# A change to a kernel

A Trainium2 kernel in raw Bass. Each change is traced through the code before it is run; then its result is given, and at the end why.

## The inputs

From the reference program:

~~~python
kernel_name = 'mk_metaformer_d1_conv_nhwc256_r2_303303'
~~~

The reference program's inputs, by name, type and shape:

~~~text
x: float32 [1, 64, 128, 128]
L0_conv_ln_w: float32 [64, 128, 128]
L0_conv_ln_b: float32 [64, 128, 128]
L0_conv_wq: float32 [128, 64]
L0_conv_wk: float32 [128, 64]
L0_conv_wv: float32 [128, 64]
L0_conv_wb: float32 [4, 64]
L0_conv_wg_w: float32 [128, 64]
L0_conv_wg_b: float32 [128]
L0_conv_wrep_w: float32 [64, 128]
L0_conv_wrep_b: float32 [64]
L0_ffn_Wg: float32 [128, 8]
L0_ffn_bg: float32 [8]
L0_ffn_W1: float32 [8, 128, 512]
L0_ffn_b1: float32 [8, 512]
L0_ffn_W2: float32 [8, 512, 128]
L0_ffn_b2: float32 [8, 128]
~~~

## The kernel

This version passes the check below. Parts that the changes do not touch are left out, as marked.

~~~python
from contextlib import ExitStack
import concourse.bass as bass
from concourse import mybir
P = 128
F32 = mybir.dt.float32
F32R = mybir.dt.float32r
F16 = mybir.dt.float16
I32 = mybir.dt.int32
ALU = mybir.AluOpType
ACT = mybir.ActivationFunctionType
AX_X = mybir.AxisListType.X
RSQRT_SEED = float(0x5F3759DF)
BIG = 3.0e38
class Chain:
    def __init__(self, engine, sem):
        self.engine, self.sem, self.count = engine, sem, 0
    def link(self, instruction):
        self.count += 1
        instruction.then_inc(self.sem, 1)
        self.engine.wait_ge(self.sem, self.count)
def wait(engine, sem, value):
    if isinstance(value, int) and value <= 0:
        return
    engine.wait_ge(sem, value)
def rsqrt(nc, chain, y, v, a, b):
    seed_bits = a.bitcast(I32)
    chain.link(nc.vector.tensor_scalar(seed_bits, v.bitcast(I32), 1, None, ALU.arith_shift_right))
    chain.link(nc.vector.tensor_scalar(y.bitcast(I32), seed_bits, -1.0, RSQRT_SEED, ALU.mult, ALU.add))
    for _ in range(3):
        chain.link(nc.vector.tensor_tensor(a, y, y, ALU.mult))
        chain.link(nc.vector.scalar_tensor_tensor(b, a, -0.5, v, ALU.mult, ALU.mult))
        chain.link(nc.vector.scalar_tensor_tensor(y, b, 1.5, y, ALU.add, ALU.mult))
def build(nc, x, ln_w, ln_b, wq, wk, wv, wb, wg_w, wg_b, wrep_w, wrep_b, Wg, bg, W1, b1, W2, b2, out):
    _, C, H, W = x.shape
    NH = wb.shape[0]
    HC = wq.shape[0]
    D = HC // NH
    HALF = H // 2
    R = 4
    UNITS = H // R
    NQ = R * W
    ROWSTATS = 6
    CH = 4
    CR = HALF // CH
    E, _, HID = W1.shape
    HB = HID // P
    TOKENS = C * H
    TILE = 256
    SLOT_TILES = TOKENS // TILE + E - 1
    TILES = 2 * SLOT_TILES
    ROW = W + 4
    IN_BUFS = 8
    YO_BUFS = 4
    B2_ROWS = 33
    WPIECE = E * HID // UNITS
    assert W == P and H == P and 2 * C == P and HC == P and UNITS % 2 == 0
    with ExitStack() as ctx:
        def sb(name, shape, dt=F32):
            return ctx.enter_context(nc.sbuf_tensor(name, shape, dt))
        def psum(name, shape=(P, 512), dt=F32):
            return ctx.enter_context(nc.psum_tensor(name, list(shape), dt))
        def sem(name):
            return ctx.enter_context(nc.semaphore(name))
# ... lines 64 to 102 left out
        before = sb("before", [P, P])
# ... lines 104 to 122 left out
        def sba(name, shape, dt=F32):
            return attention_memory.enter_context(nc.sbuf_tensor(name, shape, dt))
# ... lines 125 to 139 left out
        L = [sba(f"L{p}", [P, NH, R, P]) for p in range(2)]
# ... lines 141 to 152 left out
        w4 = og[0]
        ogT = sba("ogT", [P, NQ])
        attention_memory.close()
        def sbm(name, shape, dt=F32):
            return ctx.enter_context(nc.sbuf_tensor(name, shape, dt))
# ... lines 158 to 185 left out
        routed = [nc.dram_tensor(f"routed{k}", [SLOT_TILES * TILE, ROW], F32, kind="Internal").ap() for k in range(2)]
        expert_out = [nc.dram_tensor(f"expert_out{k}", [TOKENS + SLOT_TILES * TILE, W], F32, kind="Internal").ap() for k in range(2)]
        S = [psum(f"S{h}") for h in range(NH)]
        PT = [psum(f"PT{i}") for i in range(2)]
        A = psum("A")
        B = psum("B")
        AB = [A, B]
# ... lines 193 to 234 left out
        og_ready = sem("og_ready")
        ogt_full = sem("ogt_full")
        ogt_ready = sem("ogt_ready")
        oproj_done = sem("oproj_done")
        ffn_in = sem("ffn_in")
        small_in = sem("small_in")
# ... lines 241 to 283 left out
        LEAD = 8
        def chunk(c):
            return slice(c * CR, (c + 1) * CR)
        block = ctx.enter_context(nc.Block())
        FIRST = 6
        LAST = UNITS + 4
        def attention_steps(step, engine):
            for s in range(FIRST):
                step(s, s % 2)
            with engine.Fori(FIRST // 2, UNITS // 2) as g:
                step(2 * g, 0)
                step(2 * g + 1, 1)
            for s in range(UNITS, LAST):
                step(s, s % 2)
        def unit(s, p, delay, operation, *args):
            u = s - delay
            if not isinstance(u, int) or 0 <= u < UNITS:
                operation(u, (p + delay) % 2, *args)
        def rows(u, p):
            if isinstance(u, int):
                return slice((u // 2) * R, (u // 2) * R + R)
            g0 = (u - p) * (R // 2)
            return bass.ds(g0, R)
        BODY = 8
        LOOPS = (5, 45, 77)
# ... lines 309 to 323 left out
        def tile_stages(s):
            if not isinstance(s, int):
                return True, True, True, True
            return s + 1 < TILES, 0 <= s < TILES, 1 <= s <= TILES, s >= 2
        def tile_at(t):
            return slice(t, t + 1) if isinstance(t, int) else bass.ds(t, 1)
        def sent_count(b, t):
            return 32 * ((t - b) // YO_BUFS + 1) if t >= b else 0
        def expert_of(engine, table, t, step):
            return engine.value_load(table[0:1, tile_at(t)], min_val=0, max_val=(E - 1) * step)
        GROUPS = HALF // R
        def pool_rows(g):
            return 1 + g % 2
        def row_statistics(first, stop):
            for i in range(first, stop):
                last = nc.vector.bn_stats(rowstat[:, i, :], xt[:, i, :])
            return last
        def row_scales(chain, k, eps):
            me, ve = rowstat[:, k, 1], rowstat[:, k, 2]
            mo, vo = rowstat[:, k, 4], rowstat[:, k, 5]
            chain.link(nc.vector.tensor_tensor(mean[:, k], me, mo, ALU.add))
            chain.link(nc.vector.tensor_scalar(mean[:, k], mean[:, k], 0.5, None, ALU.mult))
            chain.link(nc.vector.tensor_tensor(tmp_a[:, k], me, mo, ALU.subtract))
            chain.link(nc.vector.scalar_tensor_tensor(tmp_a[:, k], tmp_a[:, k], 0.25, tmp_a[:, k], ALU.mult, ALU.mult))
            chain.link(nc.vector.tensor_tensor(tmp_b[:, k], ve, vo, ALU.add))
            chain.link(nc.vector.scalar_tensor_tensor(var[:, k], tmp_b[:, k], 1.0 / W, tmp_a[:, k], ALU.mult, ALU.add))
            chain.link(nc.vector.tensor_scalar(rstd2[:, k], var[:, k], eps, None, ALU.add))
            rsqrt(nc, chain, rstd[:, k], rstd2[:, k], tmp_a[:, k], tmp_b[:, k])
        def power_of_two(chain, scale, square, bits, bits2):
            chain.link(nc.vector.tensor_scalar(bits, square.bitcast(I32), 23, None, ALU.arith_shift_right))
            chain.link(nc.vector.tensor_scalar(bits2, bits, -125.0, None, ALU.add))
            chain.link(nc.vector.tensor_scalar(bits, bits2, 1, None, ALU.arith_shift_right))
            chain.link(nc.vector.tensor_scalar(bits2, bits, -1.0, 141.0, ALU.mult, ALU.add))
            chain.link(nc.vector.tensor_scalar(scale.bitcast(I32), bits2, 23, None, ALU.arith_shift_left))
        @block.sync
        def _(sp):
# ... lines 360 to 401 left out
            def sent_through(t):
                for b in range(YO_BUFS):
                    wait(sp, y_sent[b], sent_count(b, t))
            def load_rows(t):
                slot, n = divmod(t, SLOT_TILES)
                wait(sp, y_sent[t % YO_BUFS], sent_count(t % YO_BUFS, t - IN_BUFS))
                sp.dma_start(rows_in[t % IN_BUFS], routed_v[slot][n]).then_inc(rows_loaded[t % IN_BUFS], 16)
            LATER = SLOT_TILES + IN_BUFS
# ... lines 410 to 435 left out
        def _(pool):
# ... lines 437 to 464 left out
            def copy_x1(u, p):
                if p == 0:
                    wait(pool, xs_ready, u)
                    nc.gpsimd.tensor_copy(xf[:].rearrange("p (r w) -> p r w", w=W), x1[:, rows(u, 0), :]).then_inc(xf_ready, 1)
            def low_x(u, p):
                hi = slice(p * C, (p + 1) * C)
                lo = slice((1 - p) * C, (2 - p) * C)
                pool.wait_ge(xs_high, u + 1)
                wait(pool, og_ready, 2 * (u - 2))
                nc.gpsimd.tensor_tensor(xs[p][lo], xf[hi], xs[p][hi], ALU.subtract).then_inc(xs_ready, 1)
            def gate(u, p, half):
                pool.wait_ge(norm_done, 2 * u + half + 1)
                if half == 0:
                    wait(pool, ogt_full, u - 1)
                    pool.wait_ge(xs_ready, min(u + 3, UNITS) if isinstance(u, int) else u + 3)
                k = slice(2 * half, 2 * half + 2)
                nc.gpsimd.tensor_tensor(og[p][:, k, :], gt[p][:, k, :], on[half][:], ALU.mult).then_inc(og_part, 1)
                pool.wait_ge(og_part, 2 * u + half + 1)
                nc.gpsimd.tensor_tensor(og[p][:, k, :], og[p][:, k, :], on[half][:], ALU.add).then_inc(og_ready, 1)
            def step(s, p):
                unit(s, p, 0, copy_x1)
                unit(s, p, 3, gate, 0)
                unit(s, p, 3, gate, 1)
                unit(s, p, 0, low_x)
# ... lines 489 to 495 left out
                last.then_inc(xn_pooled, 1)
            pool.wait_ge(xn_pooled, GROUPS)
            pool.wait_ge(blanked, 96)
            def scatter_rows(k, i):
                pool.indirect_dma_start(routed[k], bass.IndirectOffsetOnAxis(ap=pos[k][:, i:i + 1], axis=0),
                                        pay[:, i, :], None).then_inc(scattered[k], 16)
            def send_rows(t):
                pool.wait_ge(y_ready, t + 1)
                if t + 2 < TILES:
                    pool.wait_ge(h_full, 2 * (t + 2) + 1)
                for k in range(2):
                    pool.indirect_dma_start(
                        expert_out[t // SLOT_TILES],
                        bass.IndirectOffsetOnAxis(ap=row_place[t % IN_BUFS][:, k, W + 1:W + 2], axis=0),
                        yo[t % YO_BUFS][:, k, :], None).then_inc(y_sent[t % YO_BUFS], 16)
            pool.wait_ge(meta_ready, 1)
            for i in range(HALF):
                scatter_rows(0, i)
            pool.wait_ge(meta_ready, 2)
            due = [LEAD + (HALF - LEAD) * t // (SLOT_TILES - 8) for t in range(SLOT_TILES)]
            for t in range(SLOT_TILES):
                for i in range(due[t - 1] if t else 0, min(HALF, due[t])):
                    scatter_rows(1, i)
                send_rows(t)
            for t in range(SLOT_TILES, TILES):
                send_rows(t)
        @block.scalar
        def _(act):
            for c in range(CH):
                if c >= 2:
                    act.wait_ge(lnw_used, c - 1)
                for f in range(2):
                    act.dma_start(lnw_sb[f * C:(f + 1) * C, c % 2], lwv[f, :, chunk(c), :]).then_inc(lnw_in[c % 2], 16)
                if c < 2:
                    for f in range(2):
                        act.dma_start(lnb_sb[f * C:(f + 1) * C, c % 2], lbv[f, :, chunk(c), :]).then_inc(lnb_in[c % 2], 16)
            chain = Chain(act, act_step)
            act.wait_ge(w_in, 12 * 16)
            nc.scalar.activation(wrep_ordered[:].rearrange("o (h c) -> o h c", h=NH),
                                 wrep_raw[:].rearrange("o (c h) -> o h c", h=NH), ACT.Copy).then_inc(wrep_reordered, 1)
            for n in range(3):
                chain.link(nc.scalar.activation(square_junk[:, 0:C], wraw[:, n, 0, :], ACT.Square,
                                                accum_out=sums[:, n:n + 1]))
            for c in range(2, CH):
                act.wait_ge(lnw_used, c + 1)
                for f in range(2):
                    act.dma_start(lnb_at[c][f * C:(f + 1) * C], lbv[f, :, chunk(c), :]).then_inc(lnb_in[c % 2], 16)
            for c in range(CH):
                act.wait_ge(x1_ready, c + 1)
                for k in range(2 if c < CH // 2 else 0):
                    last = nc.scalar.activation(square_junk.rearrange("p (r w) -> p r w", w=W),
                                                x1[:, c * CR + k * CR // 2:c * CR + (k + 1) * CR // 2, :],
                                                ACT.Square, accum_out=xsq[:, 2 * c + k:2 * c + k + 1])
                    if c == CH // 2 - 1 and k == 1:
                        last.then_inc(squares_ready, 1)
                    else:
                        chain.link(last)
                for n in range(c * (CR // R), (c + 1) * (CR // R)):
                    act.wait_ge(bias_done, n + 1)
                    nc.scalar.activation(bias_rows[:, n * NQ:(n + 1) * NQ], S[n % 4][0:2 * NH, :], ACT.Copy).then_inc(bias_copied, 1)
            def high_x(u, p):
                act.wait_ge(xf_ready, (u - p) // 2 + 1)
                wait(act, vg_full, 2 * (u - 1))
                hi = slice(p * C, (p + 1) * C)
                nc.scalar.activation(xs[p][hi], xf[hi], ACT.Copy).then_inc(xs_high, 1)
            def copy_qk(u, p, n):
                act.wait_ge(qk_full, 2 * u + n + 1)
                if n == 0:
                    wait(act, s_full, 2 * (u - 1))
                nc.scalar.activation(qk[n][p][:], A[:], ACT.Copy).then_inc(qk_ready, 1)
            def gate_and_high_v(u, p, half):
                act.wait_ge(vg_full, 2 * u + half + 1)
                wait(act, og_ready, 2 * (u - 2) + half + 1)
                av = A[:].rearrange("p (r s c) -> p r s c", r=2, s=2)
                nc.scalar.activation(gt[p][:, 2 * half:2 * half + 2, :], av[:, :, 1, :], ACT.Tanh, scale=0.5)
                nc.scalar.activation(vh[p][:, 2 * half:2 * half + 2, :, 0:D],
                                     av[:, :, 0, :].rearrange("p r (h d) -> p r h d", d=D), ACT.Copy).then_inc(vg_high, 1)
            def high_p(u, p, i):
                act.wait_ge(pt_full, 4 * u + i + 1)
                wait(act, pv_done, 4 * u + i - 1)
                nc.scalar.activation(ph[i % 2][:], PT[i % 2][:], ACT.Copy).then_inc(ph_ready, 1)
            def exponentials(u, p, h):
                act.wait_ge(logits_ready, 4 * u + h + 1)
                for i in range(R):
                    last = nc.scalar.activation(L[p][:, h, i, :], L[p][:, h, i, :], ACT.Exp, scale=-1.0,
                                                bias=lmin[p][:, h * R + i:h * R + i + 1])
                last.then_inc(exp_done, 1)
            def copy_og(u, p):
                act.wait_ge(ogt_full, u + 1)
                wait(act, oproj_done, u)
                nc.scalar.activation(ogT[:], B[:], ACT.Copy).then_inc(ogt_ready, 1)
            def step(s, p):
                unit(s, p, 2, exponentials, 3)
                unit(s, p, 1, gate_and_high_v, 0)
                unit(s, p, 2, high_p, 0)
                unit(s, p, 0, high_x)
                unit(s, p, 2, high_p, 1)
                unit(s, p, 1, gate_and_high_v, 1)
                unit(s, p, 1, exponentials, 0)
                unit(s, p, 0, copy_qk, 0)
                unit(s, p, 1, exponentials, 1)
                unit(s, p, 0, copy_qk, 1)
                unit(s, p, 2, high_p, 2)
                unit(s, p, 2, high_p, 3)
                unit(s, p, 3, copy_og)
                unit(s, p, 1, exponentials, 2)
            attention_steps(step, act)
            for g in range(GROUPS):
                act.wait_ge(stage_T, g + 1)
                wait(act, lg_full, g - 1)
                nc.scalar.activation(xnT[g % 2], PT[g % 2][:], ACT.Copy).then_inc(xnT_ready, 1)
            act.wait_ge(gap_ready, 1)
            nc.scalar.activation(gate_e[:], key[:], ACT.Exp).then_inc(gate_exp, 1)
            act.wait_ge(ffn_in, 32)
            act.wait_ge(res_done, UNITS)
            for n in range(2):
                raw = w_raw[n][:].rearrange("p a r w -> p (a r w)")
                last = nc.scalar.activation(w_h[n][:].rearrange("p e b d -> p (e b d)"), raw, ACT.Square,
                                            accum_out=wsq[:, n:n + 1])
                if n == 0:
                    chain.link(last)
                else:
                    last.then_inc(wsq_ready, 1)
            act.wait_ge(hscale_ready, 1)
            for n in range(2):
                nc.scalar.activation(w_h[n][:].rearrange("p e b d -> p (e b d)"), w_raw[n][:].rearrange("p a r w -> p (a r w)"),
                                     ACT.Copy, scale=hscale[:, n:n + 1]).then_inc(w_high, 1)
            def tile_step(s, m, _=None):
                tokens, first, second, weighting = tile_stages(s)
                q = m % 2
                if tokens:
                    t, p = s + 1, 1 - q
                    act.wait_ge(fxT_full, t + 1)
                    nc.scalar.activation(fx_h[p][:], AB[p][:, 0:TILE], ACT.Copy).then_inc(fx_high, 1)
                if first:
                    t, p = s, q
                    e = expert_of(act, b1_at, s, HB)
                    for pair in range(2):
                        act.wait_ge(h_full, 2 * t + pair + 1)
                        for k in range(2):
                            b = 2 * pair + k
                            last = nc.scalar.activation(hf[p][:, b, :], S[2 * p + pair][:, k * TILE:(k + 1) * TILE], ACT.Gelu,
                                                        scale=inv_hscale[:, 0:1], bias=b1_flat[:, bass.ds(e + b, 1)])
                        last.then_inc(gelu_done, 1)
                if weighting:
                    t, p, b = s - 2, q, (m - 2) % YO_BUFS
                    wait(act, y_sent[b], sent_count(b, t - YO_BUFS) if isinstance(t, int) else (t - b) * (32 // YO_BUFS))
                    act.wait_ge(y_full, t + 1)
                    for k in range(2):
                        last = nc.scalar.activation(yo[b][:, k, :], PT[p][:, k * P:(k + 1) * P], ACT.Copy,
                                                    scale=rows_in[(m - 2) % IN_BUFS][:, k, W:W + 1])
                    last.then_inc(y_ready, 1)
            act.wait_ge(table_ready, 2)
            act.wait_ge(small_in, 16 * (E + 4))
            tile_steps(act, tile_step)
        @block.vector
        def _(dve):
            chain = Chain(dve, dve_step)
            for c in range(CH):
                loaded = range(c, c + 1) if c < CH - 2 else range(c, CH) if c == CH - 2 else range(0)
                for n in loaded:
                    dve.wait_ge(x_in[n], 32)
                    last = row_statistics(n * CR, (n + 1) * CR)
                if loaded:
                    chain.link(last)
                    row_scales(chain, slice(loaded[0] * CR, (loaded[-1] + 1) * CR), 1e-6)
                k = chunk(c)
                for i in range(c * CR, (c + 1) * CR):
                    last = nc.vector.tensor_scalar(x1[:, i, :], xt[:, i, :], mean[:, i:i + 1], rstd[:, i:i + 1],
                                                   ALU.subtract, ALU.mult)
                chain.link(last)
                dve.wait_ge(lnw_in[c % 2], 32 * (c // 2 + 1))
                nc.vector.tensor_tensor(x1[:, k, :], x1[:, k, :], lnw_sb[:, c % 2], ALU.mult).then_inc(lnw_used, 1)
            chain.link(nc.vector.tensor_tensor(tmp_a[:], rstd[:], rstd[:], ALU.mult))
            chain.link(nc.vector.tensor_tensor(tmp_b[:], tmp_a[:], var[:], ALU.mult))
            nc.vector.tensor_reduce(gstat[:, 0:1], tmp_b[:], AX_X, ALU.add).then_inc(rowvar_ready, 1)
            dve.wait_ge(const_ready, 1)
            dve.wait_ge(w_in, 12 * 16)
            chain.link(nc.vector.tensor_copy(bg_f[0:1, :], bgrow[:]))
            chain.link(nc.vector.tensor_copy(bg_h[:], bg_f[:]))
            chain.link(nc.vector.tensor_tensor(bg_l[:], bg_f[:], bg_h[:], ALU.subtract))
            chain.link(nc.vector.tensor_copy(ones_r[:], ones[:]))
            dve.wait_ge(rowvar_summed, 1)
            chain.link(nc.vector.tensor_scalar(gstat[:, 1:2], B[:, 0:1], 1.0 / (P * HALF), 1e-5, ALU.mult, ALU.add))
            rsqrt(nc, chain, grstd[:], gstat[:, 1:2], gtmp[:, 0:1], gtmp2[:, 0:1])
            dve.wait_ge(lnw_used, CH)
            for c in range(CH):
                k = chunk(c)
                dve.wait_ge(lnb_in[c % 2], 32 * (c // 2 + 1))
                nc.vector.scalar_tensor_tensor(x1[:, k, :], x1[:, k, :], grstd[:, 0:1], lnb_at[c],
                                               ALU.mult, ALU.add).then_inc(x1_ready, 1)
            dve.wait_ge(x1_ready, CH)
            for k in range(CH, 2 * CH):
                half = x1[:, k * CR // 2:(k + 1) * CR // 2, :].rearrange("p r w -> p (r w)")
                chain.link(nc.vector.tensor_tensor_reduce(
                    dve_square_junk, half, half, scale=1.0, scalar=0.0, op0=ALU.mult, op1=ALU.add,
                    accum_out=xsq[:, k:k + 1]))
            dve.wait_ge(squares_ready, 1)
            nc.vector.tensor_reduce(sums[:, 3:4], xsq[:], AX_X, ALU.add).then_inc(sums_ready, 1)
            dve.wait_ge(squares_summed, 1)
            chain.link(nc.vector.tensor_copy(gstat[:, 0:4], B[:, 0:4]))
            chain.link(nc.vector.tensor_scalar(gstat[:, 4:7], gstat[:, 0:3], gstat[:, 3:4], 1e-30, ALU.mult, ALU.max))
            power_of_two(chain, scales[:, 0:3], gstat[:, 4:7], ebits[:, 0:3], ebits2[:, 0:3])
            chain.link(nc.vector.reciprocal(inv_scales[:, 0:3], scales[:, 0:3]))
            chain.link(nc.vector.tensor_scalar(bias_scale[:], scales[:, 0:1], scales[:, 1:2], float(D) ** 0.5, ALU.mult, ALU.mult))
            chain.link(nc.vector.tensor_scalar(logit_scale[:], inv_scales[:, 0:1], inv_scales[:, 1:2], -float(D) ** -0.5, ALU.mult, ALU.mult))
            dve.wait_ge(w_transposed, 1)
            for n in range(3):
                last = nc.vector.tensor_scalar(w4[:, n, :], PT[0][:, n * P:(n + 1) * P], scales[:, n:n + 1], None, ALU.mult)
            chain.link(nc.vector.tensor_copy(w4[:, 3, :], PT[0][:, 3 * P:4 * P]))
            chain.link(nc.vector.tensor_copy(w4h[:], w4[:]))
            for f in range(2):
                k = slice(f * C, (f + 1) * C)
                last = nc.vector.tensor_tensor(w4l[k, f], w4[k], w4h[k], ALU.subtract)
            chain.link(last)
            dve.wait_ge(wrep_transposed, 1)
            for f in range(2):
                last = nc.vector.tensor_scalar(wrepT[:, f * C:(f + 1) * C], PT[1][:, 0:C], inv_scales[:, 2:3], 0.5, ALU.mult, ALU.mult)
            chain.link(last)
            nc.vector.tensor_copy(turn[0][:], scales[:, 0:1]).then_inc(weights_ready, 1)
            def low_v(u, p, half):
                dve.wait_ge(vg_high, 2 * u + half + 1)
                av = A[:].rearrange("p (r s c) -> p r s c", r=2, s=2)
                nc.vector.tensor_tensor(vl[p][:, 2 * half:2 * half + 2, :, 0:D],
                                        av[:, :, 0, :].rearrange("p r (h d) -> p r h d", d=D),
                                        vh[p][:, 2 * half:2 * half + 2, :, 0:D], ALU.subtract).then_inc(vg_low, 1)
            def low_p(u, p, i):
                dve.wait_ge(ph_ready, 4 * u + i + 1)
                nc.vector.tensor_tensor(pl[i % 2][:], PT[i % 2][:], ph[i % 2][:], ALU.subtract).then_inc(pl_ready, 1)
            def logits(u, p, h):
                if h % 2 == 0:
                    dve.wait_ge(s_full, 2 * u + h // 2 + 1)
                    if h == 0:
                        wait(dve, pt_full, 4 * (u - 1))
                    if h == 0 and isinstance(u, int) and u == 0:
                        dve.wait_ge(bias_in, 2 * 2 * NH * 16)
                        chain.link(nc.vector.tensor_scalar(biasN[:], biasN[:], bias_scale[:, 0:1], None, ALU.mult))
                    nc.vector.memset(turn[h // 2][:], 0.0)
                for i in range(R):
                    last = nc.vector.tensor_tensor_reduce(
                        out=L[p][:, h, i, :], in0=S[h][:, i * P:(i + 1) * P], in1=biasN[:, h, :],
                        scale=logit_scale[:, 0:1], scalar=BIG, op0=ALU.add, op1=ALU.min,
                        accum_out=lmin[p][:, h * R + i:h * R + i + 1])
                last.then_inc(logits_ready, 1)
            def normalise(u, p, half):
                dve.wait_ge(pv_done, 4 * u + 2 * half + 2)
                ov = B[:, 0:2 * NH * (D + 1)].rearrange("p (r h d) -> p r h d", r=2, h=NH)
                wait(dve, og_ready, 2 * u + half - 1)
                nc.vector.reciprocal(rden[half][:], ov[:, :, :, D]).then_inc(rden_ready, 1)
                dve.wait_ge(rden_ready, 2 * u + half + 1)
                nc.vector.tensor_tensor(on[half][:].rearrange("p r (h d) -> p r h d", d=D), ov[:, :, :, 0:D],
                                        rden[half][:].unsqueeze(3).broadcast_to([P, 2, NH, D]), ALU.mult).then_inc(norm_done, 1)
            def residual(u, p):
                dve.wait_ge(oproj_done, u + 1)
                k = slice(p * C, (p + 1) * C)
                dst = xt[k, rows(u, p), :].rearrange("p r w -> p (r w)")
                nc.vector.scalar_tensor_tensor(dst, B[k, :], brep[k, 0:1], dst, ALU.add, ALU.add).then_inc(res_done, 1)
            def step(s, p):
                unit(s, p, 1, logits, 1)
                unit(s, p, 4, residual)
                unit(s, p, 2, low_p, 0)
                unit(s, p, 2, low_p, 1)
                unit(s, p, 1, low_v, 1)
                unit(s, p, 1, logits, 2)
                unit(s, p, 1, logits, 3)
                unit(s, p, 2, normalise, 0)
                unit(s, p, 2, low_p, 2)
                unit(s, p, 2, low_p, 3)
                unit(s, p, 0, logits, 0)
                unit(s, p, 2, normalise, 1)
                unit(s, p, 0, low_v, 0)
            def step_and_statistics(s, p):
                step(s, p)
                if isinstance(s, int) and UNITS <= s <= UNITS + 1:
                    complete = (s - 3) // 2 * R
                    dve.wait_ge(res_done, s - 3)
                    row_statistics(24 * (s - UNITS), min(24 * (s - UNITS + 1), complete))
            attention_steps(step_and_statistics, dve)
            row_statistics(48, HALF - R)
            dve.wait_ge(res_done, UNITS)
            chain.count = 0
            chain.sem = dve_step2
            chain.link(nc.vector.memset(pay[:, :, W + 2:ROW], 0.0))
            chain.link(row_statistics(HALF - R, HALF))
            row_scales(chain, slice(0, HALF), 1e-5)
            nc.vector.tensor_copy(gtmp[:, 0:1], rstd[:, 0:1]).then_inc(rows_scaled, 1)
            for g in range(GROUPS):
                for i in range(g * R, (g + 1) * R - pool_rows(g)):
                    last = nc.vector.tensor_scalar(pay[:, i, 0:W], xt[:, i, :], mean[:, i:i + 1], rstd[:, i:i + 1],
                                                   ALU.subtract, ALU.mult)
                last.then_inc(xn_ready, 1)
            dve.wait_ge(bgate_spread, 1)
            chain.link(nc.vector.tensor_copy(bgate_all[:], B[:, E:2 * E]))
            dve.wait_ge(lg_full, GROUPS)
            dve.wait_ge(const_ready, 1)
            rows_e = [P, HALF, E]
            spread = lambda v: v.unsqueeze(2).broadcast_to(rows_e)
            chain.link(nc.vector.tensor_tensor(lg[:], S[2][:].rearrange("p (i e) -> p i e", e=E),
                                                bgate_all[:].unsqueeze(1).broadcast_to(rows_e), ALU.add))
            for k in range(2):
                chain.link(nc.vector.tensor_reduce(top[k][:], lg[:], AX_X, ALU.max))
                chain.link(nc.vector.tensor_tensor(r_a[:], lg[:], spread(top[k][:]), ALU.is_equal))
                chain.link(nc.vector.tensor_tensor(r_b[:], r_a[:], order8[:].unsqueeze(1).broadcast_to(rows_e), ALU.mult))
                chain.link(nc.vector.tensor_reduce(key[:], r_b[:], AX_X, ALU.max))
                chain.link(nc.vector.tensor_tensor(oh[k][:], r_b[:], spread(key[:]), ALU.is_equal))
                if k == 0:
                    chain.link(nc.vector.scalar_tensor_tensor(lg[:], oh[0][:], -BIG, lg[:], ALU.mult, ALU.add))
            nc.vector.tensor_tensor(key[:], top[1][:], top[0][:], ALU.subtract).then_inc(gap_ready, 1)
            def route(k):
                src, dst, other = oh[k], r_b, picked
                step_rows = 1
                while step_rows < HALF:
                    nc.vector.tensor_copy(dst[:, 0:step_rows, :], src[:, 0:step_rows, :])
                    chain.link(nc.vector.tensor_tensor(dst[:, step_rows:, :], src[:, step_rows:, :], src[:, 0:HALF - step_rows, :], ALU.add))
                    src, dst, other = dst, other, dst
                    step_rows *= 2
                assert src is picked
                nc.vector.tensor_tensor(r_b[:], picked[:], oh[k][:], ALU.subtract).then_inc(totals_ready, 1)
                dve.wait_ge(totals_ready, k + 1)
                dve.wait_ge(totals_summed, 2 * k + 2)
                chain.link(nc.vector.tensor_copy(counts[:], B[:, 0:2 * E]))
                tf, tg, th = tiles_f
                chain.link(nc.vector.tensor_scalar(tiles_i[:], counts[:, E:2 * E], float(TILE - 1), None, ALU.add))
                chain.link(nc.vector.tensor_scalar(tiles_j[:], tiles_i[:], TILE.bit_length() - 1, None, ALU.arith_shift_right))
                chain.link(nc.vector.tensor_copy(tf[:], tiles_j[:]))
                a, b = tf, tg
                for d in (1, 2, 4):
                    nc.vector.tensor_copy(b[:, 0:d], a[:, 0:d])
                    chain.link(nc.vector.tensor_tensor(b[:, d:], a[:, d:], a[:, 0:E - d], ALU.add))
                    a, b = b, (th if a is tf else a)
                inclusive = a
                chain.link(nc.vector.tensor_tensor(first_row[:], inclusive[:], tf[:], ALU.subtract))
                chain.link(nc.vector.scalar_tensor_tensor(first_row2[:], first_row[:], float(TILE), counts[:, 0:E], ALU.mult, ALU.add))
                chain.link(nc.vector.tensor_tensor(r_b[:], r_b[:], first_row2[:].unsqueeze(1).broadcast_to(rows_e), ALU.add))
                chain.link(nc.vector.tensor_tensor(r_a[:], r_b[:], oh[k][:], ALU.mult))
                chain.link(nc.vector.tensor_reduce(posf[:], r_a[:], AX_X, ALU.add))
                chain.link(nc.vector.tensor_copy(pos[k][:], posf[:]))
                return inclusive
            def expert_table(k, inclusive):
                chain.link(nc.vector.memset(tile_expert[:], 0.0))
                for e in range(E - 1):
                    chain.link(nc.vector.tensor_scalar(tile_cmp[:], tile_no[:], inclusive[0:1, e:e + 1], None, ALU.is_ge))
                    chain.link(nc.vector.tensor_tensor(tile_expert[:], tile_expert[:], tile_cmp[:], ALU.add))
                mine = slice(k * SLOT_TILES, (k + 1) * SLOT_TILES)
                chain.link(nc.vector.tensor_scalar(w_at[:, mine], tile_expert[:], float(HID), None, ALU.mult))
                nc.vector.tensor_scalar(b1_at[:, mine], tile_expert[:], float(HB), None, ALU.mult).then_inc(table_ready, 1)
                dve.wait_ge(table_ready, k + 1)
            inclusive = route(0)
            dve.wait_ge(gate_exp, 1)
            chain.link(nc.vector.tensor_scalar(key[:], gate_e[:], 1.0, None, ALU.add))
            chain.link(nc.vector.reciprocal(weight[0][:], key[:]))
            chain.link(nc.vector.tensor_tensor(weight[1][:], gate_e[:], weight[0][:], ALU.mult))
            chain.link(nc.vector.tensor_copy(pay[:, :, W], weight[0][:]))
            nc.vector.tensor_copy(pay_place, token_id[:]).then_inc(meta_ready, 1)
            expert_table(0, inclusive)
# ... lines 851 to 894 left out
            def add_first(g, j):
                if j == 0:
                    dve.wait_ge(y0_in, 32 * g + 32)
                k = bass.ds(g * CR + j * R, R)
                nc.vector.scalar_tensor_tensor(xt[:, k, :], shared[:, k, :], y_scale[:, 0:1], xt[:, k, :],
                                               ALU.mult, ALU.add).then_inc(y0_added, 1)
# ... lines 901 to 907 left out
        def _(pe):
# ... lines 909 to 915 left out
            pe.wait_ge(rowvar_ready, 1)
            nc.tensor.matmul(B[:, 0:1], ones[:], gstat[:, 0:1], start=True, stop=True).then_inc(rowvar_summed, 1)
            pe.wait_ge(wb_in, 32)
            for n in range(HALF // R):
                if n % (CR // R) == 0:
                    pe.wait_ge(x1_ready, n // (CR // R) + 1)
                if n == HALF // R - 3:
                    pe.wait_ge(sums_ready, 1)
                    nc.tensor.matmul(B[:, 0:4], ones[:], sums[:, 0:4], start=True, stop=True).then_inc(squares_summed, 1)
                wait(pe, bias_copied, n - 3)
                nc.tensor.matmul(S[n % 4][0:2 * NH, :], wb_sb[:], x1[:, n * R:(n + 1) * R, :].rearrange("p r w -> p (r w)"),
                                 start=True, stop=True).then_inc(bias_done, 1)
            pe.wait_ge(weights_ready, 1)
            def project_qk(u, p, n):
                if n == 0:
                    wait(pe, vg_low, 2 * u)
                    pe.wait_ge(xs_ready, u + 1)
                else:
                    pe.wait_ge(qk_ready, 2 * u + 1)
                nc.tensor.matmul(A[:], w4h[:, n, :], xs[p][:], start=True, stop=False)
                nc.tensor.matmul(A[:], w4l[:, p, n, :], xs[p][:], start=False, stop=True).then_inc(qk_full, 1)
            def project_vg(u, p, half):
                if half == 0:
                    pe.wait_ge(qk_ready, 2 * u + 2)
                else:
                    pe.wait_ge(vg_low, 2 * u + 1)
                av = A[:].rearrange("p (r s c) -> p r s c", r=2, s=2)
                flags = dict(skip_group_check=True)
                for r in range(2):
                    i = 2 * half + r
                    xi = xs[p][:, i * P:(i + 1) * P]
                    nc.tensor.matmul(A[:, r * 256:(r + 1) * 256], xi, w4h[:, 2:4, :], start=r == 0, stop=False, **flags)
                    nc.tensor.matmul(A[:, r * 256:(r + 1) * 256], xi, w4l[:, p, 2:4, :], start=False, stop=False, **flags)
                for part in (bg_h, bg_l):
                    last = nc.tensor.matmul(av[:, :, 1, :], ones_r[:], part[:].unsqueeze(1).broadcast_to([P, 2, P]),
                                            start=False, stop=part is bg_l, **flags)
                last.then_inc(vg_full, 1)
            def scores(u, p, pair):
                if pair == 0:
                    pe.wait_ge(qk_ready, 2 * u + 2)
                wait(pe, logits_ready, 4 * (u - 1) + 2 * pair + 2)
                q, k = (qk[n][p] for n in range(2))
                for i in range(R):
                    c = slice(i * P, (i + 1) * P)
                    for h in (2 * pair, 2 * pair + 1):
                        d = slice(h * D, (h + 1) * D)
                        last = nc.tensor.matmul(S[h][:, c], q[d, c], k[d, c], start=True, stop=True)
                last.then_inc(s_full, 1)
            def transpose_p(u, p, i):
                if i == 0:
                    pe.wait_ge(exp_done, 4 * u + 4)
                wait(pe, pl_ready, 4 * u + i - 1)
                for h in range(NH):
                    last = nc.tensor.transpose(PT[i % 2][:, h * P:(h + 1) * P], L[p][:, h, i, :], identity[:])
                last.then_inc(pt_full, 1)
            def values(u, p, i):
                pe.wait_ge(pl_ready, 4 * u + i + 1)
                if i % 2 == 0:
                    pe.wait_ge(vg_low, 2 * u + i // 2 + 1)
                if i == 0:
                    wait(pe, res_done, u - 1)
                if i == 2:
                    pe.wait_ge(norm_done, 2 * u + 1)
                    wait(pe, ogt_ready, u)
                for h in range(NH):
                    k = slice(h * P, (h + 1) * P)
                    o = ((i % 2) * NH + h) * (D + 1)
                    dst = B[:, o:o + D + 1]
                    nc.tensor.matmul(dst, ph[i % 2][:, k], vh[p][:, i, h, :], start=True, stop=False)
                    nc.tensor.matmul(dst, ph[i % 2][:, k], vl[p][:, i, h, :], start=False, stop=False)
                    last = nc.tensor.matmul(dst, pl[i % 2][:, k], vh[p][:, i, h, :], start=False, stop=True)
                last.then_inc(pv_done, 1)
            def transpose_og(u, p):
                pe.wait_ge(og_ready, 2 * u + 2)
                if isinstance(u, int) and u == UNITS - 1:
                    pe.wait_ge(res_done, u)
                pe.wait_ge(norm_done, min(2 * u + 3, 2 * UNITS) if isinstance(u, int) else 2 * u + 3)
                for i in range(R):
                    last = nc.tensor.transpose(B[:, i * P:(i + 1) * P], og[p][:, i, :], identity[:])
                last.then_inc(ogt_full, 1)
            def project_out(u, p):
                pe.wait_ge(ogt_ready, u + 1)
                pe.wait_ge(norm_done, min(2 * u + 4, 2 * UNITS) if isinstance(u, int) else 2 * u + 4)
                nc.tensor.matmul(B[:], wrepT[:], ogT[:], start=True, stop=True).then_inc(oproj_done, 1)
            def step(s, p):
                unit(s, p, 0, project_qk, 0)
                unit(s, p, 2, transpose_p, 2)
                unit(s, p, 0, project_qk, 1)
                unit(s, p, 2, values, 0)
                unit(s, p, 2, transpose_p, 3)
                unit(s, p, 2, values, 1)
                unit(s, p, 0, scores, 0)
                unit(s, p, 3, transpose_og)
                unit(s, p, 2, values, 2)
                unit(s, p, 0, project_vg, 0)
                unit(s, p, 2, values, 3)
                unit(s, p, 1, transpose_p, 0)
                unit(s, p, 1, transpose_p, 1)
                unit(s, p, 3, project_out)
                unit(s, p, 0, project_vg, 1)
                unit(s, p, 0, scores, 1)
            attention_steps(step, pe)
            pe.wait_ge(res_done, UNITS)
            pe.wait_ge(small_in, 16 * (E + 4))
            nc.tensor.matmul(B[:, E:2 * E], ones[0:1, :], bgate_row[:], start=True, stop=True).then_inc(bgate_spread, 1)
            def transpose_rows(g):
                pe.wait_ge(xn_ready, g + 1)
                pe.wait_ge(xn_pooled, g + 1)
                wait(pe, xnT_ready, g - 1)
                for i in range(R):
                    last = nc.tensor.transpose(PT[g % 2][:, i * P:(i + 1) * P], pay[:, g * R + i, 0:W], identity[:])
                last.then_inc(stage_T, 1)
            def gate_logits(g):
                pe.wait_ge(xnT_ready, g + 1)
                for i in range(R):
                    n = g * R + i
                    last = nc.tensor.matmul(S[2][:, n * E:(n + 1) * E], xnT[g % 2][:, i * P:(i + 1) * P], wg_sb[:],
                                            start=True, stop=True)
                last.then_inc(lg_full, 1)
            for g in range(GROUPS):
                transpose_rows(g)
                if g:
                    gate_logits(g - 1)
            gate_logits(GROUPS - 1)
            for k in range(2):
                pe.wait_ge(totals_ready, k + 1)
                nc.tensor.matmul(B[:, 0:E], before[:], picked[:, HALF - 1, :], start=True, stop=True).then_inc(totals_summed, 1)
                nc.tensor.matmul(B[:, E:2 * E], ones[:], picked[:, HALF - 1, :], start=True, stop=True).then_inc(totals_summed, 1)
            pe.wait_ge(wsq_ready, 1)
            nc.tensor.matmul(A[:, 0:2], ones[:], wsq[:], start=True, stop=True).then_inc(wsq_summed, 1)
            pe.wait_ge(b1_summing, 1)
            nc.tensor.matmul(B[:, 0:1], ones[:], b1_sum[:], start=True, stop=True).then_inc(b1_summed, 1)
            b2_flat = b2_parts[:].rearrange("o e b d -> o (e b d)")
            w1_h, w1_l, w2_h, w2_l = (w[:].rearrange("p e b d -> p (e b d)") for w in (w_h[0], w_l[0], w_h[1], w_l[1]))
            def tile_step(s, m, e_second=None):
                tokens, first, second, weighting = tile_stages(s)
                q = m % 2
                e_first = None
                if tokens:
                    t, p, b = s + 1, 1 - q, (m + 1) % IN_BUFS
                    pe.wait_ge(rows_loaded[b], 16 * (t // IN_BUFS + 1) if isinstance(t, int) else (t - b) * (16 // IN_BUFS) + 16)
                    for k in range(2):
                        last = nc.tensor.transpose(AB[p][:, k * P:(k + 1) * P], rows_in[b][:, k, 0:W], identity[:])
                    last.then_inc(fxT_full, 1)
                if first:
                    t, p = s, q
                    e_first = expert_of(pe, w_at, s, HID)
                    pe.wait_ge(fx_ready, t + 1)
                    for pair in range(2):
                        for k in range(2):
                            dst = S[2 * p + pair][:, k * TILE:(k + 1) * TILE]
                            block_at = bass.ds(e_first + (2 * pair + k) * P, P)
                            nc.tensor.matmul(dst, w1_h[:, block_at], fx_h[p][:], start=True, stop=False)
                            nc.tensor.matmul(dst, w1_h[:, block_at], fx_l[p][:], start=False, stop=False)
                            last = nc.tensor.matmul(dst, w1_l[:, block_at], fx_h[p][:], start=False, stop=True)
                        last.then_inc(h_full, 1)
                if second:
                    t, p = s - 1, 1 - q
                    if e_second is None:
                        e_second = expert_of(pe, w_at, s - 1, HID)
                    wait(pe, y_ready, t - 1)
                    nc.tensor.matmul(PT[p][:, 0:2 * P].rearrange("p (k d) -> p k d", k=2), ones_x[:],
                                     b2_flat[0:B2_ROWS, bass.ds(e_second, P)].unsqueeze(1).broadcast_to([B2_ROWS, 2, P]),
                                     start=True, stop=False, skip_group_check=True)
                    pe.wait_ge(hl_ready, 2 * t + 2)
                    for b in range(HB):
                        block_at = bass.ds(e_second + b * P, P)
                        for h_part, w_part in ((hh, w2_h), (hl, w2_h), (hh, w2_l)):
                            for k in range(2):
                                last = nc.tensor.matmul(PT[p][:, k * P:(k + 1) * P], h_part[p][:, b, k * P:(k + 1) * P],
                                                        w_part[:, block_at], start=False,
                                                        stop=b == HB - 1 and w_part is w2_l, skip_group_check=True)
                    last.then_inc(y_full, 1)
                return e_first
            pe.wait_ge(table_ready, 2)
            pe.wait_ge(w_split, 2)
            tile_steps(pe, tile_step)
INPUTS = ["x", "L0_conv_ln_w", "L0_conv_ln_b", "L0_conv_wq", "L0_conv_wk", "L0_conv_wv", "L0_conv_wb", "L0_conv_wg_w",
          "L0_conv_wg_b", "L0_conv_wrep_w", "L0_conv_wrep_b", "L0_ffn_Wg", "L0_ffn_bg", "L0_ffn_W1", "L0_ffn_b1",
          "L0_ffn_W2", "L0_ffn_b2"]
def kernel(**inputs):
    import numpy as np
    import concourse.bacc as bacc
    from concourse.bass_utils import run_bass_kernel_spmd
    nc = bacc.Bacc("TRN2", target_bir_lowering=False, num_devices=1)
    arrays, args = {}, []
    for name in INPUTS:
        a = np.ascontiguousarray(inputs[name])
        arrays[f"in_{name}"] = a
        args.append(nc.dram_tensor(f"in_{name}", a.shape, mybir.dt.from_np(a.dtype), kind="ExternalInput").ap())
    out = nc.dram_tensor("out", list(inputs["x"].shape), F32, kind="ExternalOutput").ap()
# ... lines 1107 to 1110 left out
~~~

## The check

Each version is built for the chip and then run in the instruction-level simulator with its race detector on. The run must end, and the outputs must be finite and agree with the reference within bounds. A version can fail by a data race, a semaphore race, a deadlock, NaN or inf, wrong values, a read of memory that it has not written, or a refusal by the build. The simulator fills memory that was never written with NaN and refuses most reads of bytes that still belong to an earlier tile.

## Change 1, to the kernel above

~~~diff
--- before.py
+++ after.py
@@ -1000,6 +1000,7 @@
             def step(s, p):
                 unit(s, p, 0, project_qk, 0)
                 unit(s, p, 2, transpose_p, 2)
+                unit(s, p, 4, project_out)
                 unit(s, p, 0, project_qk, 1)
                 unit(s, p, 2, values, 0)
                 unit(s, p, 2, transpose_p, 3)
@@ -1011,7 +1012,6 @@
                 unit(s, p, 2, values, 3)
                 unit(s, p, 1, transpose_p, 0)
                 unit(s, p, 1, transpose_p, 1)
-                unit(s, p, 3, project_out)
                 unit(s, p, 0, project_vg, 1)
                 unit(s, p, 0, scores, 1)
             attention_steps(step, pe)
~~~

### Trace

1. Hunk one adds `unit(s, p, 4, project_out)` to the PE step, after `transpose_p` 2 and before `project_qk` 1. Hunk two removes `unit(s, p, 3, project_out)` from between `transpose_p` 1 and `project_vg` 1. Touched: PSUM bank B (written), `wrepT` and `ogT` (read), waits on `ogt_ready` and `norm_done`, and the increment of `oproj_done`. Shapes are unchanged.

2. Range of the new call. `unit` calls the operation when 0 <= s-4 < UNITS. `LAST = UNITS + 4`, so the last step is UNITS+3 and gives u = UNITS-1. All units are projected, the first at s=4, a static step since `FIRST = 6`. The parity argument (p+4)%2 is not used by `project_out`. This part closes.

3. Is bank B still held by another user when the moved matmul writes it? At step s with u=s-4, `pe.wait_ge(norm_done, ... 2 * u + 4)` asks for 2(s-3)+2, which means both normalise halves of unit s-3 have read B. `ogt_ready` >= s-3 covers the copy of unit s-4. The following `values(s-2, 0)` has `wait(pe, res_done, u - 1)`, that is s-3, so the residual of unit s-4 has read B. The bank's order holds, if those waits can be met.

4. Does anything in PE step 3 need the removed `project_out(0)`? Consumers of `oproj_done` are `copy_og(u)`, which waits for u, and `residual(u)`, which waits for u+1. At step 3 `copy_og(0)` waits for 0, which is skipped. `residual(0)` has delay 4, so it belongs to DVE step 4. Step 3 asks for nothing from the moved instruction.

5. DVE step 4. The order is `logits(3,1)`, `residual(0)`, `low_p(2,0)`, `low_p(2,1)`, `low_v(3,1)`, and on. `logits(3,1)` has h=1 and no wait of its own. `residual(0)` begins `dve.wait_ge(oproj_done, u + 1)`, so it needs 1. The increment now comes only from PE step 4. Everything later on this queue stands behind that wait; the Trainium skill gives VectorE a strict FIFO.

6. PE step 4, ahead of `project_out(0)`: `project_qk(4,0)`, then `transpose_p(2,2)`. Can these run while DVE stands at `residual(0)`? `project_qk(4,0)` has `wait(pe, vg_low, 2 * u)`, so `vg_low` >= 8. Increments come from `low_v`: half 0 at delay 0, half 1 at delay 1. Through DVE step 3 these are half 0 of units 0..3 (four) and half 1 of units 0..2 (three), total 7. The eighth is `low_v(3,1)` in DVE step 4, after `residual(0)`. PE therefore stops at its first wait of step 4.

7. Check for a second link. `transpose_p(2,2)` has `wait(pe, pl_ready, 4 * u + i - 1)`, so 8+2-1 = 9. `low_p` has delay 2, so through DVE step 3 units 0 and 1 give 8. The ninth is `low_p(2,0)`, again after `residual(0)` in DVE step 4. Even without the first link, this one would hold PE before `project_out(0)`.

8. Could any other source break the cycle? `oproj_done` is incremented in the printed lines only by `project_out`; `vg_low` only by `low_v`; `pl_ready` only by `low_p`. ACT supplies `vg_high` and `ph_ready`, which feed those DVE instructions but do not replace them. `attention_steps` issues steps in order with no reordering, this being raw code. PE waits are on its own queue, and the skill's reordering there pulls only weight loads forward, not matmuls.

9. Contrast with the former place, to test the count: `project_out(0)` sat late in PE step 3, behind `transpose_p(2,1)`, whose need is `pl_ready` 8, met by DVE step 3. Then `oproj_done` reached 1 without anything from DVE step 4. The former order had no such cycle.

10. Left out, among other lines: part of `kernel`, a `tile_step` and `tile_steps`. `tile_step` and `tile_steps` come after attention and do not bear on step 4.

11. Weighing: bank B's ordering (step 3) would hold and gives no race. The wait cycle DVE `residual(0)` → PE `project_out(0)` → PE `project_qk(4,0)` → DVE `low_v(3,1)` → behind `residual(0)` is met on every schedule at s=4, before any output is written. The forecast is a hang, with PE waiting on `vg_low` 8 and DVE on `oproj_done` 1.

Verdict before the run: it deadlocks (chance of passing: 2 in 100).

### Result

The version deadlocked.

~~~text
DeadlockException: Deadlock detected!
simulate(): machine quiescent with 17 timeline(s) still parked — deadlock:
  core 0 I-113: parked on SemWait { wait: SyncWait { sync_type: semaphore, id: 174, ant_name: Some("scattered0"), wait_mode: sem_ge_imm, wait_value: Some(1024), wait_reg: None }, receive_overhead_ns: 0 }
  core 0 I-1770: parked on SemWait { wait: SyncWait { sync_type: semaphore, id: 132, ant_name: Some("qk_full"), wait_mode: sem_ge_imm, wait_value: Some(9), wait_reg: None }, receive_overhead_ns: 4 }
  core 0 I-3810: parked on SemWait { wait: SyncWait { sync_type: semaphore, id: 150, ant_name: Some("oproj_done"), wait_mode: sem_ge_imm, wait_value: Some(1), wait_reg: None }, receive_overhead_ns: 7 }
  core 0 I-395: parked on SemWait { wait: SyncWait { sync_type: semaphore, id: 137, ant_name: Some("norm_done"), wait_mode: sem_ge_imm, wait_value: Some(5), wait_reg: None }, receive_overhead_ns: 8 }
[cut]
~~~

## Trying a fix

Steps 5 to 7 of the trace found this fault: DVE is parked on `oproj_done` 1 in `residual(0)`. `qk_full` 9 is ACT's `copy_qk(4,0)` behind PE's stopped `project_qk(4,0)`; `norm_done` 5 is Pool's `gate(2,0)`. `residual` must follow `low_p` 0 and `low_v` 1. The message is cut.

~~~diff
--- before.py
+++ after.py
@@ -753,8 +753,8 @@
             def step(s, p):
                 unit(s, p, 1, logits, 1)
-                unit(s, p, 4, residual)
                 unit(s, p, 2, low_p, 0)
                 unit(s, p, 2, low_p, 1)
                 unit(s, p, 1, low_v, 1)
+                unit(s, p, 4, residual)
                 unit(s, p, 1, logits, 2)
                 unit(s, p, 1, logits, 3)
~~~

At step 4 DVE now supplies `pl_ready` 9 and 10 and `vg_low` 8 before `residual(0)`. These need only PE step 3 and ACT and Pool work that does not wait for `project_out(0)`. `values(2,0)` still waits for `res_done` 1, so bank B keeps its order, and the last `transpose_og` keeps its `res_done` wait. The new risk is a second cycle through `low_p(2,1)` or a left-out wait; the counts traced show none. Chance of passing: 93 in 100.

The patched version passed the check.

The pass confirms that no wait circle is left with `residual` behind `low_v` 1; the patched version was not run on a chip. The patch cures the fault and keeps the later `project_out`. It gives up `residual`'s place ahead of both `low_p` calls. The code shows another place, untested: put `project_out` at delay 4 first in the PE step, where `project_out(0)` needs only `ogt_ready` 1 and `norm_done` 4.

## Why change 1 failed

The deciding rule comes from the code: a wait blocks the later instructions of its own stream, and here the only increments stood behind waits in a circle. Before the change `project_out(0)` stood in PE step 3, and neither its own waits nor those ahead of it needed anything from DVE step 4, so `residual(0)` could stand early in DVE step 4. A chip running these streams would hang too (not run).

The trace in hindsight. The forecast was right. Step 6 decided it: 4 + 3 = 7 increments of `vg_low` against 8. The log bounds where PE stopped: `qk_full` never reached 9, so `project_qk(4,0)` did not complete, and the wait for `oproj_done` 1 confirms step 5. The second link of step 7, `pl_ready` 8 against 9, recounts correctly but was never reached, since PE parks earlier. In the patched version `transpose_p(2,2)` still needs 9, but `residual(0)` no longer blocks `low_p(2,0)`. The order on bank B argued in step 3 was not tested past this point by the failing version; the patched version keeps the moved `project_out` and passed with it. The counts of steps 5 and 6 use printed lines alone. That no left-out line adds an increment agrees with the log, where DVE stays parked on `oproj_done` 1 and `qk_full` stays below 9.

To carry over. When a producer moves later in an engine's stream, check whether its consumer keeps its place, and count whether the waits now ahead of the producer need increments queued behind that consumer.
